# A change to a kernel

A Trainium2 kernel in raw Bass. Each change is traced through the code before it is run; then its result is given, and at the end why.

## The inputs

From the reference program:

~~~python
kernel_name = 'mk_gnn_preln_d1_gnn_r32_0dda8d'
_drawn_inputs = setup_inputs
def setup_inputs(seed: int=0):
    np.random.seed(seed)
    _w = jnp.asarray
    def _rec_inputs():
        import jax
        import jax.numpy as jnp
        _gk = jax.random.key(seed)
        x = -0.0001006 + 1 * jax.random.normal(jax.random.fold_in(_gk, 1), (3125, 96), jnp.float32)
        _s = jax.random.randint(jax.random.fold_in(_gk, 2), (50000,), 0, 3125, jnp.int32)
        _d = jax.random.randint(jax.random.fold_in(_gk, 3), (50000,), 0, 3125, jnp.int32)
        _loop = jnp.arange(3125, dtype=jnp.int32)
        src = jnp.concatenate([_s, _d, _loop])
        dst = jnp.concatenate([_d, _s, _loop])
        _o = jnp.argsort(dst, stable=True)
        src = src[_o]
        dst = dst[_o]
        edge_attr_17 = jax.random.uniform(jax.random.fold_in(_gk, 11), (103125, 17), jnp.float32, 0.0, 1)
        return (x, src, dst, edge_attr_17)
    x, src, dst, edge_attr_17 = _rec_inputs()
    def _L0_gnn_setup():
        import jax, jax.numpy as jnp
        import numpy as np
        N = 50000
        E = 25000
        D = 96
        ED = 17
        key = jax.random.key(seed)
        ks = jax.random.split(key, 12)
        x = jax.random.normal(ks[0], (N, D), dtype=jnp.float32)
        edge_index = jax.random.randint(ks[1], (2, E), 0, N, dtype=jnp.int64)
        edge_attr = jax.random.uniform(ks[2], (E, ED), dtype=jnp.float32)
        s = 1.0 / np.sqrt(ED)
        W1 = jax.random.uniform(ks[3], (D, ED), jnp.float32, -s, s)
        b1 = jax.random.uniform(ks[4], (D,), jnp.float32, -s, s)
        s = 1.0 / np.sqrt(D)
        W2 = jax.random.uniform(ks[5], (D, D), jnp.float32, -s, s)
        b2 = jax.random.uniform(ks[6], (D,), jnp.float32, -s, s)
        Ws = jax.random.uniform(ks[7], (D, D), jnp.float32, -s, s)
        bs = jax.random.uniform(ks[8], (D,), jnp.float32, -s, s)
        Wn = jax.random.uniform(ks[9], (D, D), jnp.float32, -s, s)
        bn = jax.random.uniform(ks[10], (D,), jnp.float32, -s, s)
        return {'x': x, 'edge_index': edge_index, 'edge_attr': edge_attr, 'W1': W1, 'b1': b1, 'W2': W2, 'b2': b2, 'Ws': Ws, 'bs': bs, 'Wn': Wn, 'bn': bn}
    _L0_gnn_all = _L0_gnn_setup()
    _L0_gnn_in = {k: v for k, v in _L0_gnn_all.items() if k in ('W1', 'b1', 'W2', 'b2', 'Ws', 'bs', 'Wn', 'bn')}
    del _L0_gnn_all
    return {'x': x, 'src': src, 'dst': dst, 'edge_attr_17': edge_attr_17, 'L0_gnn_W1': _L0_gnn_in['W1'], 'L0_gnn_b1': _L0_gnn_in['b1'], 'L0_gnn_W2': _L0_gnn_in['W2'], 'L0_gnn_b2': _L0_gnn_in['b2'], 'L0_gnn_Ws': _L0_gnn_in['Ws'], 'L0_gnn_bs': _L0_gnn_in['bs'], 'L0_gnn_Wn': _L0_gnn_in['Wn'], 'L0_gnn_bn': _L0_gnn_in['bn']}
def setup_inputs(seed=0):
    import zlib
    import numpy as np
    out = dict(_drawn_inputs(seed))
    spreads = {}
    factors = {}
    for name, (base, spread) in spreads.items():
        noise = np.random.default_rng([zlib.crc32(name.encode()), seed]).standard_normal(out[name].shape)
        drawn = base * np.exp(spread * noise) if base else spread * noise
        out[name] = jnp.asarray(drawn.astype(out[name].dtype))
    for name, factor in factors.items():
        out[name] = (out[name] * factor).astype(out[name].dtype)
    return out
~~~

## The kernel

This version passes the check below. Parts that the changes do not touch are left out, as marked.

~~~python
import concourse.bass as bass
from concourse import mybir
from contextlib import ExitStack
N, D, ED, E = 3125, 96, 17, 103125
P = 128
TILE = P
BLOCK = 4
HALF = 4
HTILES = BLOCK * HALF
UNIT = 2 * HALF
TILES = -(-E // TILE)
BLOCKS = -(-TILES // BLOCK)
UNITS = BLOCKS // UNIT
REST = BLOCKS - UNITS * UNIT
HALVES = -(-BLOCKS // HALF)
TPAD = HALVES * HTILES
PADS = TPAD * TILE - E
BPAD = HALVES * HALF
PEG = (3, 3)
BANKS = 2
RBUFS = 4
SLOTS = 2 * BLOCK
UPEG = sum(PEG)
PMAX = max(PEG)
WIN = 32
SWEEP = 512
SWEEPS = -(-N // SWEEP)
AGGW = SWEEPS * SWEEP
NP = 125
NC = N // NP
OWN_S, CHUNK_S, FINAL_S, STORE_S = 2, 4, 6, 7
LIMS = -(-(BLOCKS + UNIT) // UNIT)
CHUNKS = [(0, 9), (9, 17), (17, NC)]
SHARES = [(5, 4), (4, 4), (4, 4)]
assert [sum(n) for n in SHARES] == [c1 - c0 for c0, c1 in CHUNKS]
NPARTS = 3
RAW_BLOCKS = HALF
RAW = RAW_BLOCKS * BLOCK
A_PART = [0, 0, 0, 1, 1, 1, 2]
W_PART = [0, 1, 2, 0, 1, 2, 0]
KA = len(A_PART) * ED
KS = KA + NPARTS
KP = P
assert AGGW >= N + WIN and KS <= P and 0 < REST <= HALF and TILES - UNITS * UNIT * BLOCK <= HTILES - PMAX
PICKS = PMAX * TILE
PICK_ROW = TILE + 2
PICKS_LATE = 3
PAIR = 2
ROW_SLOTS = [(0, 16), (16, 28), (28, 36), (36, 48), (48, 56), (56, 72), (72, 80)]
ROW_TURNS = {4 + i: (80 + 4 * i, 84 + 4 * i) for i in range(PAIR * UNIT - 4)}
ROW_J = HTILES - PMAX - 1
ROW_TILES = [(2 * u + 1) * HTILES + ROW_J for u in range(3, UNITS, PAIR)]
ROW_GROUPS = len(ROW_TILES)
assert UNITS % PAIR == 1 and ROW_GROUPS == UNITS // PAIR - 1 and max(b for _, b in ROW_TURNS.values()) == TILE and HTILES - PMAX - ROW_J == 1
def peg_before(u, k):
    return UPEG * u + (0 if k else -PEG[0])
def peg_slices(k):
    work = [(j, c) for j in range(PEG[k]) for c in range(NC)]
    return [work[q * len(work) // HALF:(q + 1) * len(work) // HALF] for q in range(HALF)]
def peg_slot(k, q, slot):
    part = peg_slices(k)[q]
    return part[slot * len(part) // SLOTS:(slot + 1) * len(part) // SLOTS]
def picks_before(h, q):
    return HALF * (h - 1) + 1 + q
def peg_ends(k, q):
    return [j for j, c in peg_slices(k)[q] if c == NC - 1]
def peg_bank(k, j):
    return (j + k * PEG[0]) % BANKS
def peg_reuse(k, j):
    order = [peg_bank(a, b) for a in range(2) for b in range(PEG[a])] * 2
    at = UPEG + j + k * PEG[0]
    return next(d for d in range(1, at) if order[at - d] == order[at])
def gnn_layer(nc, x, src, src_rows, row_src, dst, attr, attr_rows, w1, w1_part, b1, w2, ws, wn, out):
    fp32, bf16, fp16, i32 = (mybir.dt.float32, mybir.dt.bfloat16, mybir.dt.float16, mybir.dt.int32)
    ALU = mybir.AluOpType
    ACT = mybir.ActivationFunctionType
    AX = mybir.AxisListType
    x_v = x.rearrange("(p c) f -> p c f", p=NP)
    x_rows = x.rearrange("(c p) f -> p c f", p=NP)
    h_dram = nc.dram_tensor("h_rows", [N, D], fp32, kind="Internal").ap()
    h_v = h_dram.rearrange("(p c) f -> p c f", p=NP)
    with ExitStack() as ctx:
        def sb(name, shape, dt=fp32):
            return ctx.enter_context(nc.sbuf_tensor(name, shape, dt))
        def sem(name):
            return ctx.enter_context(nc.semaphore(name))
        def bank(name, dt=fp32):
            return ctx.enter_context(nc.psum_tensor(name, [P, 2048 // mybir.dt.size(dt)], dt))
# ... lines 89 to 126 left out
        first = sb("first", [P, 1])
# ... lines 128 to 130 left out
        raw_stats = sb("raw_stats", [P, RAW, 6])
        raw_stat = sb("raw_stat", [P, 6, RAW])
        idx_sb = [sb(f"idx{k}", [P, HTILES], i32) for k in range(2)]
        srcb = [sb(f"srcb{k}", [NP, PICKS], i32) for k in range(2)]
        srcx = [sb(f"srcx{k}", [NP, PICKS], fp16) for k in range(2)]
        pick = [sb(f"pick{k}", [NP, NC, PMAX, PICK_ROW], bf16) for k in range(2)]
        nat = [sb(f"nat{k}", [P, HTILES, ED]) for k in range(2)]
        nat_r = sb("nat_r", [P, HTILES, ED])
        stack = [sb(f"stack{k}", [P, HTILES, KP], bf16) for k in range(2)]
# ... lines 140 to 142 left out
        g_sb = [sb(f"gathered{k}", [P, HTILES, D]) for k in range(2)]
# ... lines 144 to 154 left out
        ps_g = [bank(f"ps_g{k}") for k in range(BANKS)]
# ... lines 156 to 172 left out
        srcb_in = [sem(f"srcb_in{k}") for k in range(2)]
        nat_in = [sem(f"nat_in{k}") for k in range(2)]
        stackT_in = [sem(f"stackT_in{k}") for k in range(2)]
        srcx_done, pick_done, ahi_done, ar_done, amid_done, stack_done = (
            sem(n) for n in ("srcx_done", "pick_done", "ahi_done", "ar_done", "amid_done", "stack_done"))
        gathered = [sem(f"gathered_in{s}") for s in range(UNIT)]
# ... lines 179 to 182 left out
        peg_done, evac_done = sem("peg_done"), sem("evac_done")
# ... lines 184 to 187 left out
            sem("m_" + n) for n in ("nat", "idx", "gather", "t", "copy", "l1", "relu", "l2", "msg", "hot", "scat",
                                    "agg", "dst", "mask"))
        block = ctx.enter_context(nc.Block())
        def known(i):
            return isinstance(i, int)
        def wait_count(eng, s, count):
            if not (known(count) and count < 1):
                eng.wait_ge(s, count)
        def landed(u, s):
            if known(u) and u < 0:
                return 0
            k, q = s // HALF, s % HALF
            each = max(0, min(BLOCK, HTILES - PEG[k] - q * BLOCK))
            first = BLOCK if k == 0 else each
            if known(u) and u == UNITS:
                each_last = max(0, min(BLOCK, TILES - (UNITS * UNIT + s) * BLOCK))
                return 16 * (first + each * (UNITS - 1) + each_last)
            return 16 * first + 16 * each * u
        def unit_of(at):
            return PAIR * at[0] + 1 + at[1]
        def last_slot(eng, at):
            v, a = at
            if a == 0 and not (known(v) and v == 0):
                eng.wait_ge(row_copied, 16 * v)
            else:
                eng.wait_ge(gathered[UNIT - 1], 16 * v + 16 * (2 + a))
        def rows_free(eng, v):
            eng.wait_ge(row_idx_in, 16 * v + 16)
            eng.nop(nofuse=True)
            if known(v):
                eng.wait_ge(h_out, 32 * len(CHUNKS))
            else:
                eng.wait_ge(row_copied, 16 * v)
            eng.nop(nofuse=True)
        def row_numbers(engine, part):
            return nc.values_load_multi_w_load_instructions(
                row_idx[0:1, part[0]:part[1]], engines=[engine], min_val=0, max_val=N - 1,
                skip_runtime_bounds_check_because="node numbers of the edge list are below N")[1]
        def row_gathers(eng, part, rows):
            for p, r in zip(range(*part), rows):
                eng.dma_start(row_sb[p:p + 1, :], h_dram[bass.ds(r, 1), :]).then_inc(rows_in, 16)
        def next_block(u, s):
            return (u, s + 1) if s < UNIT - 1 else (u + 1, 0)
        def flag_on(eng):
            eng.wait_ge(flag_ready, 1)
            return eng.value_load(misfits[0:1, 0:1], min_val=0, max_val=TPAD * TILE)
        assert max(c for k in range(2) for j, c in peg_slices(k)[0]) < NC * (HALF - 1) // HALF
        NODE_TASKS = -(-NC // 4)
        NODE_EARLY = 5
        assert 2 < NODE_EARLY < NODE_TASKS <= NODE_EARLY + 2
# ... lines 238 to 243 left out
        def _(sp):
# ... lines 245 to 248 left out
            def load_attr(u, k):
                h = 2 * u + k
                wait_count(sp, ar_done, h - 1)
                sp.dma_start(nat[k][:, :, :], attr[h]).then_inc(nat_in[k], 16)
            def load_half(u, k, at=None, parts=(None, None), first=None):
                h = 2 * u + k
                wait_count(sp, srcx_done, h - 1)
                if not (known(u) and h == 0):
                    last_tiles = src_rows[bass.ds(h * HTILES + HTILES - PMAX, PMAX), :]
                    sp.dma_start(srcb[k][:, :], last_tiles.rearrange("t e -> (t e)").unsqueeze(0)
                                 .broadcast_to([NP, PICKS])).then_inc(srcb_in[k], 16)
                if not known(u) or u > 0:
                    load_attr(u + k, 1 - k)
                if parts[0] is not None:
                    row_gathers(sp, parts[0], row_numbers(mybir.EngineType.SP, parts[0]))
                for q in range(HALF):
                    if at is not None and HALF * k + q == UNIT - 1:
                        last_slot(sp, at)
                    else:
                        wait_count(sp, gathered[HALF * k + q], landed(u - 1, HALF * k + q))
                    sp.nop(nofuse=True)
                sp.dma_start(idx_sb[k][:, :], src[h]).then_inc(idx_in[k], 16)
# ... lines 271 to 274 left out
            def deliver(v, k, j):
                u = PAIR * v + 1
                sp.wait_ge(rows_in, 16 * TILE * v)
                sp.nop(nofuse=True)
                sp.wait_ge(msg_done, HALF * (2 * u + k - 1))
                sp.nop(nofuse=True)
                sp.dma_start(g_sb[k][:, j, :], row_sb[:, :]).then_inc(row_copied, 16)
            def transpose(u, k):
                h = 2 * u + k
                sp.wait_ge(stack_done, h + 1)
                sp.nop(nofuse=True)
                wait_count(sp, l1_done, HALF * (h - 1))
                sp.nop(nofuse=True)
                sp.dma_start_transpose(stackT[k][:, :, :], stack[k][:, :, :].rearrange("p t f -> p (t f)")
                                       ).then_inc(stackT_in[k], 16)
# ... lines 290 to 310 left out
            def pair(v):
                u = unit_of((v, 0))
                transpose(u, 1)
                if not (known(v) and v == 0):
                    deliver(v, 1, ROW_J)
                rows = not (known(v) and v == ROW_GROUPS)
                slots = ROW_SLOTS if rows else [None] * len(ROW_SLOTS)
                if rows:
                    sp.dma_start(row_idx[:, :], row_src[:, bass.ds(TILE * v, TILE)]).then_inc(row_idx_in, 16)
                load_half(u + 1, 0, (v, 0), (None, slots[0]), first=v if rows else None)
                transpose(u + 1, 0)
                load_half(u + 1, 1, (v, 0), slots[1:3])
                transpose(u + 1, 1)
                load_half(u + 2, 0, (v, 1), slots[3:5])
                transpose(u + 2, 0)
                load_half(u + 2, 1, (v, 1), slots[5:7])
# ... lines 327 to 338 left out
                def load_tile(t):
                    wait_count(sp, m_gather, 16 * t)
                    sp.dma_start(idx_one[:, :], src_rows[bass.ds(t, 1), :].rearrange("t p -> p t")
                                 ).then_inc(m_idx, 16)
                    wait_count(sp, m_t, t)
                    sp.dma_start(nat_one[:, :], attr_rows[bass.ds(t * TILE, TILE), :]).then_inc(m_nat, 16)
# ... lines 345 to 352 left out
        def _(pool):
            pool.memset(ones[:, :], 1.0).then_inc(ones_set, 1)
            pool.iota(diff[:, :], [[1, P]], base=0, channel_multiplier=-1).then_inc(iota_set, 1)
            pool.iota(first_i[:, :], [[1, 1]], base=0, channel_multiplier=NC).then_inc(iota_set, 1)
            pool.iota(iota_i[:, :], [[1, SWEEP]], base=0, channel_multiplier=0).then_inc(iota_set, 1)
            pool.iota(lim_i[:, :], [[NP, LIMS], [0, UNIT]], base=-NP, channel_multiplier=0).then_inc(iota_set, 1)
            def gather(u, k, tiles, rows=h_dram):
                pool.wait_ge(idx_in[k], 16 * u + 16)
                wait_count(pool, msg_done, HALF * (2 * u + k - 1))
                pool.nop(nofuse=True)
                for j in range(tiles):
                    pool.indirect_dma_start(
                        g_sb[k][:, j, :], None, rows[:, :],
                        bass.IndirectOffsetOnAxis(ap=idx_sb[k][:, j:j + 1], axis=0)
                    ).then_inc(gathered[HALF * k + j // BLOCK], 16)
            gather(0, 0, HTILES, rows=x)
            pool.wait_ge(h_out, 32 * len(CHUNKS))
            gather(0, 1, HTILES - PEG[1])
            with pool.Fori(1, 1 + PAIR) as u:
                gather(u, 0, HTILES - PEG[0])
                gather(u, 1, HTILES - PEG[1])
            with pool.Fori(1 + PAIR, UNITS, PAIR) as u:
                gather(u, 0, HTILES - PEG[0])
                gather(u, 1, HTILES - PEG[1] - 1)
                gather(u + 1, 0, HTILES - PEG[0])
                gather(u + 1, 1, HTILES - PEG[1])
            gather(UNITS, 0, TILES - UNITS * UNIT * BLOCK)
            with pool.If(flag_on(pool) > 0):
                pool.wait_ge(msg_done, BLOCKS)
                def gather_tile(t):
                    wait_count(pool, m_msg, t)
                    pool.wait_ge(m_idx, 16 * t + 16)
                    pool.nop(nofuse=True)
                    pool.indirect_dma_start(
                        g_sb[0][:, 0, :], None, h_dram[:, :],
                        bass.IndirectOffsetOnAxis(ap=idx_one[:, :], axis=0)).then_inc(m_gather, 16)
                gather_tile(0)
                with pool.Fori(1, TILES) as t:
# ... lines 391 to 394 left out
            def attr_hi(u, k):
                act.wait_ge(nat_in[k], 16 * u + 16)
                wait_count(act, stackT_in[k], 16 * u)
                a.copy(stack[k][:, :, 0:3 * ED].rearrange("p t (n f) -> p t n f", n=3),
                       nat[k][:, :, :].unsqueeze(2).broadcast_to([P, HTILES, 3, ED])).then_inc(ahi_done, 1)
            def attr_mid(u, k):
                act.wait_ge(ar_done, 2 * u + k + 1)
                a.copy(stack[k][:, :, 3 * ED:6 * ED].rearrange("p t (n f) -> p t n f", n=3),
                       nat_r[:, :, :].unsqueeze(2).broadcast_to([P, HTILES, 3, ED])).then_inc(amid_done, 1)
# ... lines 404 to 426 left out
            def relu(u, s):
                b = UNIT * u + s
                act.wait_ge(l1_done, b + 1)
                wait_count(act, l2_done, b + 1 - RBUFS)
                a.activation(r_sb[s % RBUFS][0:D, :], ps_l1[s % 2][0:D, :], ACT.Relu).then_inc(relu_done, 1)
            def own_copy(c):
                act.wait_ge(l2_done, UNIT * c + FINAL_S)
                a.copy(own_chunk[:, :], hT[:, bass.ds(c * NP, NP)]).then_inc(own_done, 1)
            def store(c):
                act.wait_ge(fin_done, c + 1)
                act.dma_start(out[bass.ds(c * NP, NP), :], fin_sb[:, :]).then_inc(row_io, 16)
            def node_evacuate(i):
                act.wait_ge(node_ps, i + 1)
                n = min(4, NC - 4 * i)
                a.copy(hT_v[:, :, 4 * i:4 * i + n],
                       ps_g[i % 2][0:D, 0:n * NP].rearrange("p (c n) -> p n c", c=n)).then_inc(node_sb, 1)
            def turn(u, s, last=False, part=None):
                k, q = s // HALF, s % HALF
                early = known(u) and u == 0 and s < HALF
                if part is not None:
                    rows = row_numbers(mybir.EngineType.Activation, part)
                if not (last and s == REST - 1):
                    relu(*next_block(u, s))
                if early and s + 1 < RAW_BLOCKS:
                    raw_normalize(s + 1)
                if q == 1 and not last:
                    attr_hi(u + 1, k)
                if q == 2 and not last:
                    attr_mid(u + 1, k)
                if s == OWN_S and not (known(u) and u == 0):
                    own_copy(u - 1)
                if s == STORE_S and not (known(u) and u == 0):
                    store(u - 1)
                if part is not None:
                    row_gathers(act, part, rows)
            def raw_normalize(q):
                for j in range(q * BLOCK, (q + 1) * BLOCK):
                    last = a.activation(g_sb[0][:, j, :], g_sb[0][:, j, :], ACT.Relu, bias=raw_stat[:, 0, j:j + 1],
                                        scale=raw_stat[:, 3, j:j + 1])
                last.then_inc(raw_done, 1)
# ... lines 467 to 484 left out
            def pair(v):
                u = unit_of((v, 0))
                for i in range(PAIR * UNIT):
                    rows = not (known(v) and v == ROW_GROUPS)
                    if rows and i == min(ROW_TURNS):
                        rows_free(act, v)
                    turn(u + i // UNIT, i % UNIT, part=ROW_TURNS.get(i) if rows else None)
# ... lines 492 to 501 left out
                def tile_step(t):
                    act.wait_ge(m_t, t + 1)
                    wait_count(act, m_l1, t)
                    a.copy(natT_one[:, :], one_t).then_inc(m_copy, 1)
                    act.wait_ge(m_l1, t + 1)
                    wait_count(act, m_l2, t)
                    a.activation(r_sb[0][0:D, 0:TILE], one_l1, ACT.Relu,
                                 bias=b1_sb[:, 0:1]).then_inc(m_relu, 1)
# ... lines 510 to 513 left out
        def _(pe):
# ... lines 515 to 520 left out
            def node_task(i):
                wait_count(pe, node_sb, i - 1)
                for c in range(min(4, NC - 4 * i)):
                    last = nc.tensor.transpose(ps_g[i % 2][0:D, c * NP:(c + 1) * NP], h_sb[:, 4 * i + c, :],
                                               ident[0:NP, 0:NP])
                last.then_inc(node_ps, 1)
# ... lines 527 to 533 left out
            def final(c):
                pe.wait_ge(own_done, c + 1)
                mm(ps_fin, own_chunk[:, :], ws_sb[:, :], start=True, stop=False)
                if known(c) and c == NC - 1:
                    pe.wait_ge(agg_done, BLOCKS)
                    mm(ps_fin, aggT[:, c * NP:(c + 1) * NP], wn_sb[:, :], start=False, stop=True).then_inc(fin_ps, 1)
                else:
                    pe.wait_ge(chunk_done, c + 1)
                    mm(ps_fin, agg_chunk[:, :], wn_sb[:, :], start=False, stop=True).then_inc(fin_ps, 1)
            def layer1(u, s):
                b = UNIT * u + s
                k, q = s // HALF, s % HALF
                if q == 0:
                    pe.wait_ge(stackT_in[k], 16 * u + 16)
                wait_count(pe, relu_done, b - 1)
                mm(ps_l1[s % 2][0:D, :], w1_s[:, :],
                   stackT[k][0:KS, q * BLOCK:(q + 1) * BLOCK, :].rearrange("k t e -> k (t e)"),
                   start=True, stop=True).then_inc(l1_done, 1)
            def layer2(u, s, j):
                b = UNIT * u + s
                if j == 0:
                    pe.wait_ge(relu_done, b + 1)
                    wait_count(pe, msg_done, b - 1)
                    if s == FINAL_S - 1 and not (known(u) and u == 0):
                        final(u - 1)
                    if known(u) and u == 1 and s == HALF:
                        pe.wait_ge(outside_ready, 1)
                        for i in range(2):
                            total = mm(ps_count, outside[:, i:i + 1], ones[:, 0:1], start=(i == 0), stop=(i == 1))
                        total.then_inc(count_ps, 1)
                last = mm(ps_l2[s % 2][:, j * D:(j + 1) * D], r_sb[s % RBUFS][:, j * TILE:(j + 1) * TILE],
                          w2_sb[:, :], start=True, stop=True)
                if j == BLOCK - 1:
                    last.then_inc(l2_done, 1)
            def scatter(u, s, j):
                b = UNIT * u + s
                if j == 0:
                    pe.wait_ge(msg_done, b + 1)
                    pe.wait_ge(hot_done, b + 1)
                    wait_count(pe, agg_done, b - 1)
                last = mm(ps_ag[s % 2][0:D, 0:WIN], msg[s % 2][:, j, :], hot[s % 2][:, j, :],
                          start=(j == 0), stop=(j == BLOCK - 1))
                if j == BLOCK - 1:
                    last.then_inc(scat_done, 1)
            def gather(u, s, slot):
                k, q = s // HALF, s % HALF
                if q == 0 and slot == 0:
                    pe.wait_ge(pick_done, picks_before(2 * u + k, HALF - 1))
                if q == 1 and slot == 0:
                    pe.wait_ge(pick_done, picks_before(2 * u + k, HALF))
                for j, c in peg_slot(k, q, slot):
                    ps = ps_g[peg_bank(k, j)]
                    if c == 0:
                        wait_count(pe, evac_done, peg_before(u, k) + j - peg_reuse(k, j) + 1)
                    at = PMAX - PEG[k] + j
                    last = mm(ps[:, 0:NPARTS * D], pick[k][:, c, at, 0:TILE],
                              h_part[:, c].rearrange("p n f -> p (n f)"), start=(c == 0), stop=(c == NC - 1))
                    if c == NC - 1:
                        last.then_inc(peg_done, 1)
            def turn(u, s, last=False):
                early = known(u) and u == 0 and s < HALF
                if not (last and s == REST - 1):
                    layer1(*next_block(u, s))
                for j in range(BLOCK):
                    if not (known(u) and UNIT * u + s < 1):
                        layer2(*((u, s - 1) if s >= 1 else (u - 1, s + UNIT - 1)), j)
                    if not (early or last):
                        gather(u, s, j)
                for j in range(BLOCK):
                    if not (known(u) and UNIT * u + s < 2):
                        scatter(*((u, s - 2) if s >= 2 else (u - 1, s + UNIT - 2)), j)
                    if not (early or last):
                        gather(u, s, BLOCK + j)
            for s in range(UNIT):
                if s == 0:
                    layer1(0, 0)
                if s == HALF:
                    pe.wait_ge(h_parts, 1)
                    pe.wait_ge(node_sb, NODE_TASKS)
                turn(0, s)
            for s in range(UNIT):
                turn(1, s)
            with pe.Fori(2, UNITS) as u:
                for s in range(UNIT):
                    turn(u, s)
            for s in range(REST):
                turn(UNITS, s, last=True)
            for j in range(BLOCK):
# ... lines 622 to 652 left out
        def _(dve):
            v = nc.vector
            steps = [0]
            def step(ins):
                steps[0] += 1
                ins.then_inc(v_step, 1)
                dve.wait_ge(v_step, steps[0])
            def attr_r(u, k):
                h = 2 * u + k
                dve.wait_ge(ahi_done, h + 1)
                wait_count(dve, amid_done, h)
                wait_count(dve, stack_done, h)
                v.tensor_tensor(nat_r[:, :, :], nat[k][:, :, :], stack[k][:, :, 0:ED],
                                ALU.subtract).then_inc(ar_done, 1)
            def attr_lo(u, k):
                h = 2 * u + k
                dve.wait_ge(amid_done, h + 1)
                v.tensor_tensor(stack[k][:, :, 6 * ED:7 * ED], nat_r[:, :, :], stack[k][:, :, 3 * ED:4 * ED],
                                ALU.subtract).then_inc(stack_done, 1)
# ... lines 672 to 714 left out
            dve.wait_ge(base_ps, 1)
            v.tensor_scalar(base_b[:, :], ps_l2[0][:, 0:BPAD], 0.0, None, ALU.max).then_inc(base_read, 1)
            dve.wait_ge(base_read, 1)
            step(v.tensor_copy(base_i[:, :], base_b[0:1, :]))
# ... lines 719 to 721 left out
            def src_offsets(u, k):
                h = 2 * u + k
                dve.wait_ge(srcb_in[k], 16 * (u + k))
                wait_count(dve, pick_done, picks_before(h - 1, 0))
                v.tensor_scalar(srcx[k][:, :], srcb[k][:, :], first[0:NP, 0:1], None,
                                ALU.subtract).then_inc(srcx_done, 1)
                dve.wait_ge(srcx_done, h + 1)
            def picks(u, k, q, part):
                h = 2 * u + k
                if q == 0 and part == 0:
                    wait_count(dve, peg_done, peg_before(u - 1, k) + PEG[k])
                cols = slice((PMAX - PEG[k]) * TILE, PICKS)
                c0, c1 = NC * q // HALF, NC * (q + 1) // HALF
                mid = c1 - PICKS_LATE
                for c in range(mid, c1) if part else range(c0, mid):
                    last = v.tensor_scalar(pick[k][:, c, PMAX - PEG[k]:PMAX, 0:TILE],
                                           srcx[k][:, cols].rearrange("p (j e) -> p j e", e=TILE), float(c), None,
                                           ALU.is_equal)
                if part:
                    last.then_inc(pick_done, 1)
            def message(u, s, pos=None):
                b, k, q = UNIT * u + s, s // HALF, s % HALF
                dve.wait_ge(l2_done, b + 1)
                if pos is not None and s == UNIT - 1:
                    last_slot(dve, pos)
                else:
                    dve.wait_ge(gathered[s], landed(u, s))
                if q == HALF - 1:
                    wait_count(dve, evac_done, peg_before(u, k) + PEG[k])
                wait_count(dve, scat_done, b - 1)
                if s == FINAL_S - 1 and not (known(u) and u == 0):
                    finish(u - 1)
                if known(u) and u == 0 and s < RAW_BLOCKS:
                    dve.wait_ge(raw_done, s + 1)
                if known(u) and u == 1 and s == HALF:
                    dve.wait_ge(count_ps, 1)
                    dve.wait_ge(early_sum, 1)
                    v.tensor_scalar(misfits[:, :], ps_count, float(-PADS), n_early[:, 0:1],
                                    ALU.add, ALU.add).then_inc(flag_ready, 1)
                v.tensor_tensor(msg[s % 2][:, :, :],
                                ps_l2[s % 2][:, 0:BLOCK * D].rearrange("p (j f) -> p j f", j=BLOCK),
                                g_sb[k][:, q * BLOCK:(q + 1) * BLOCK, :], ALU.mult).then_inc(msg_done, 1)
            def evacuate(u, k, j):
                dve.wait_ge(peg_done, peg_before(u, k) + j + 1)
                wait_count(dve, msg_done, HALF * (2 * u + k))
                v.tensor_reduce(g_sb[k][:, HTILES - PEG[k] + j, :],
                                ps_g[peg_bank(k, j)][:, 0:NPARTS * D].rearrange("p (n f) -> p f n", n=NPARTS),
                                AX.X, ALU.add).then_inc(evac_done, 1)
            def one_hot(u, s):
                b = UNIT * u + s
                wait_count(dve, scat_done, b - 1)
                v.tensor_tensor(hot[s % 2][:, :, :],
                                local[:, bass.ds(b * BLOCK, BLOCK)].unsqueeze(2).broadcast_to([P, BLOCK, WIN]),
                                iota_f[:, 0:WIN].unsqueeze(1).broadcast_to([P, BLOCK, WIN]),
                                ALU.is_equal).then_inc(hot_done, 1)
            def window(u, s):
                return dve.value_load(base_i[0:1, bass.ds(UNIT * u + s, 1)], min_val=0, max_val=N - 1)
            def aggregate(u, s, at):
                b = UNIT * u + s
                dve.wait_ge(scat_done, b + 1)
                wait_count(dve, agg_done, b)
                win = aggT[:, bass.ds(at, WIN)]
                v.tensor_tensor(win, win, ps_ag[s % 2][0:D, 0:WIN], ALU.add).then_inc(agg_done, 1)
            def turn(u, s, last=False, pos=None):
                k, q = s // HALF, s % HALF
                if pos is not None and s == 0:
                    pos = (pos[0], 0) if pos[1] else (pos[0] - 1, 1) if not known(u) or u > 1 else None
                nu, nk = (u, 1) if s < HALF else (u + 1, 0)
                pu, ps = (u, s - 1) if s else (u - 1, UNIT - 1)
                qu, qs = (u, s - 2) if s >= 2 else (u - 1, s + UNIT - 2)
                adds = not (known(u) and UNIT * u + s < 2)
                before = not (known(u) and UNIT * u + s == 0)
                more = not last and not (known(u) and u == UNITS)
                eu, ek, eq = (u, k, q - 1) if q else (u, 0, HALF - 1) if k else (u - 1, 1, HALF - 1)
                if q == 0:
                    for j in peg_ends(ek, eq) if not known(eu) or 0 < 2 * eu + ek else []:
                        evacuate(eu, ek, j)
                if before:
                    message(pu, ps, pos)
                if q == 0 and more:
                    src_offsets(nu, nk)
                if before:
                    one_hot(pu, ps)
                if more:
                    picks(nu, nk, q, 0)
                if adds:
                    at = window(qu, qs)
                if more:
                    picks(nu, nk, q, 1)
                if s == CHUNK_S + 1 and not (known(u) and u == 0):
                    dve.wait_ge(chunk_done, u)
                if adds:
                    aggregate(qu, qs, at)
                if s == CHUNK_S and not (known(u) and u == 0):
                    chunk(u - 1)
                if 0 < q < HALF - 1:
                    for j in peg_ends(k, q) if not (last or known(u) and 2 * u + k == 0) else []:
                        evacuate(u, k, j)
                if q == 2 and more:
                    attr_r(u + 1, k)
                if q == 3 and more:
                    attr_lo(u + 1, k)
                if known(u) and u == 1 and s == 1:
                    late_destinations()
            def chunk(c):
                dve.wait_ge(agg_done, UNIT * c + UNIT + CHUNK_S - 1)
                dve.wait_ge(l2_done, UNIT * c + FINAL_S)
                v.tensor_copy(agg_chunk[:, :], aggT[:, bass.ds(c * NP, NP)]).then_inc(chunk_done, 1)
            def finish(c):
                dve.wait_ge(fin_ps, c + 1)
                dve.wait_ge(row_io, 32 + 16 * c)
                v.scalar_tensor_tensor(fin_sb[:, :], ps_fin, 0.0, x_sb[:, bass.ds(c, 1), :].rearrange("p c f -> p (c f)"),
                                       ALU.max, ALU.add).then_inc(fin_done, 1)
            def raw_statistics():
                tiles = slice(0, RAW)
# ... lines 837 to 888 left out
            def pair(n):
                for a in range(PAIR):
                    for s in range(UNIT):
                        turn(unit_of((n, a)), s, pos=(n, a))
# ... lines 893 to 906 left out
                def mask(ins):
                    masks[0] += 1
                    ins.then_inc(m_mask, 1)
                    dve.wait_ge(m_mask, masks[0])
# ... lines 911 to 943 left out
def kernel(x, src, dst, edge_attr_17, L0_gnn_W1, L0_gnn_b1, L0_gnn_W2, L0_gnn_b2, L0_gnn_Ws, L0_gnn_bs,
# ... lines 945 to 948 left out
    def padded(a, fill):
        a = np.asarray(a)
        return np.concatenate([a, np.full((PADS, *a.shape[1:]), fill, a.dtype)])
    def by_half(a, fill, more=0):
        a = padded(a, fill)
        a = np.concatenate([a, np.full((more * HTILES * TILE, *a.shape[1:]), fill, a.dtype)])
        return np.ascontiguousarray(a.reshape(HALVES + more, HTILES, TILE, *a.shape[1:]).swapaxes(1, 2))
    src_rows, dst_h = padded(src, 0).reshape(TPAD, TILE), by_half(dst, -1)
# ... lines 957 to 975 left out
    args = [nc.dram_tensor(n, a.shape, mybir.dt.from_np(a.dtype), kind="ExternalInput").ap()
            for n, a in arrays.items()]
    out = nc.dram_tensor("out_rows", [N, D], mybir.dt.float32, kind="ExternalOutput").ap()
# ... lines 979 to 982 left out
~~~

## The check

Each version is built for the chip and then run in the instruction-level simulator with its race detector on. The run must end, and the outputs must be finite and agree with the reference within bounds. A version can fail by a data race, a semaphore race, a deadlock, NaN or inf, wrong values, a read of memory that it has not written, or a refusal by the build. The simulator fills memory that was never written with NaN and refuses most reads of bytes that still belong to an earlier tile.

## Change 1, to the kernel above

~~~diff
--- before.py
+++ after.py
@@ -16,12 +16,11 @@
 TPAD = HALVES * HTILES
 PADS = TPAD * TILE - E
 BPAD = HALVES * HALF
-PEG = (3, 3)
+PEG = 3
+PEGS = (3, 4)
 BANKS = 2
 RBUFS = 4
 SLOTS = 2 * BLOCK
-UPEG = sum(PEG)
-PMAX = max(PEG)
 WIN = 32
 SWEEP = 512
 SWEEPS = -(-N // SWEEP)
@@ -41,35 +40,50 @@
 KA = len(A_PART) * ED
 KS = KA + NPARTS
 KP = P
-assert AGGW >= N + WIN and KS <= P and 0 < REST <= HALF and TILES - UNITS * UNIT * BLOCK <= HTILES - PMAX
-PICKS = PMAX * TILE
+assert AGGW >= N + WIN and KS <= P and 0 < REST <= HALF and TILES - UNITS * UNIT * BLOCK <= HTILES - max(PEGS)
 PICK_ROW = TILE + 2
 PICKS_LATE = 3
 PAIR = 2
 ROW_SLOTS = [(0, 16), (16, 28), (28, 36), (36, 48), (48, 56), (56, 72), (72, 80)]
 ROW_TURNS = {4 + i: (80 + 4 * i, 84 + 4 * i) for i in range(PAIR * UNIT - 4)}
-ROW_J = HTILES - PMAX - 1
+ROW_J = HTILES - PEG - 1
 ROW_TILES = [(2 * u + 1) * HTILES + ROW_J for u in range(3, UNITS, PAIR)]
 ROW_GROUPS = len(ROW_TILES)
-assert UNITS % PAIR == 1 and ROW_GROUPS == UNITS // PAIR - 1 and max(b for _, b in ROW_TURNS.values()) == TILE and HTILES - PMAX - ROW_J == 1
-def peg_before(u, k):
-    return UPEG * u + (0 if k else -PEG[0])
-def peg_slices(k):
-    work = [(j, c) for j in range(PEG[k]) for c in range(NC)]
+assert UNITS % PAIR == 1 and ROW_GROUPS == UNITS // PAIR - 1 and max(b for _, b in ROW_TURNS.values()) == TILE and PEGS == (PEG, BLOCK) and ROW_J % BLOCK == 0
+PAIR_PEG = 2 * PAIR * PEG + 1
+def known(i):
+    return isinstance(i, int)
+def place(u):
+    return (u - 1) // PAIR, (u - 1) % PAIR
+def before(at):
+    return (at[0], at[1] - 1) if at[1] else (at[0] - 1, PAIR - 1)
+def behind(at):
+    return (at[0], at[1] + 1) if at[1] < PAIR - 1 else (at[0] + 1, 0)
+def peg(at, k):
+    return PEGS[1] if at[1] == k == 1 and not (known(at[0]) and at[0] < 0) else PEG
+def peg_before(at, k):
+    n, a = at
+    return 0 if known(n) and n < 0 else PAIR_PEG * n + PEG * (1 + 2 * a + k)
+def peg_after(at, k):
+    n, a = at
+    return 0 if known(n) and n < 0 and (n, a, k) != (-1, 1, 1) else peg_before(at, k) + peg(at, k)
+def peg_slices(at, k):
+    work = [(j, c) for j in range(peg(at, k)) for c in range(NC)]
     return [work[q * len(work) // HALF:(q + 1) * len(work) // HALF] for q in range(HALF)]
-def peg_slot(k, q, slot):
-    part = peg_slices(k)[q]
-    return part[slot * len(part) // SLOTS:(slot + 1) * len(part) // SLOTS]
+def peg_slot(at, k, q, slot):
+    part, idle = peg_slices(at, k)[q], int(at[1] == k == q == 0)
+    n = SLOTS - idle
+    return part[(slot - idle) * len(part) // n:(slot - idle + 1) * len(part) // n] if slot >= idle else []
 def picks_before(h, q):
     return HALF * (h - 1) + 1 + q
-def peg_ends(k, q):
-    return [j for j, c in peg_slices(k)[q] if c == NC - 1]
-def peg_bank(k, j):
-    return (j + k * PEG[0]) % BANKS
-def peg_reuse(k, j):
-    order = [peg_bank(a, b) for a in range(2) for b in range(PEG[a])] * 2
-    at = UPEG + j + k * PEG[0]
-    return next(d for d in range(1, at) if order[at - d] == order[at])
+def peg_ends(at, k, q):
+    return [j for j, c in peg_slices(at, k)[q] if c == NC - 1]
+def peg_bank(at, k, j):
+    n, a = at
+    first = 1 if known(n) and n < 0 else 0
+    return (PEG * (2 * a + k) + first + j) % BANKS
+def peg_reuse(at, k, j):
+    return 1 if at[1] == k == j == 0 else BANKS
 def gnn_layer(nc, x, src, src_rows, row_src, dst, attr, attr_rows, w1, w1_part, b1, w2, ws, wn, out):
     fp32, bf16, fp16, i32 = (mybir.dt.float32, mybir.dt.bfloat16, mybir.dt.float16, mybir.dt.int32)
     ALU = mybir.AluOpType
@@ -131,9 +145,9 @@
         raw_stats = sb("raw_stats", [P, RAW, 6])
         raw_stat = sb("raw_stat", [P, 6, RAW])
         idx_sb = [sb(f"idx{k}", [P, HTILES], i32) for k in range(2)]
-        srcb = [sb(f"srcb{k}", [NP, PICKS], i32) for k in range(2)]
-        srcx = [sb(f"srcx{k}", [NP, PICKS], fp16) for k in range(2)]
-        pick = [sb(f"pick{k}", [NP, NC, PMAX, PICK_ROW], bf16) for k in range(2)]
+        srcb = [sb(f"srcb{k}", [NP, PEGS[k] * TILE], i32) for k in range(2)]
+        srcx = [sb(f"srcx{k}", [NP, PEGS[k] * TILE], fp16) for k in range(2)]
+        pick = [sb(f"pick{k}", [NP, NC, PEGS[k], PICK_ROW], bf16) for k in range(2)]
         nat = [sb(f"nat{k}", [P, HTILES, ED]) for k in range(2)]
         nat_r = sb("nat_r", [P, HTILES, ED])
         stack = [sb(f"stack{k}", [P, HTILES, KP], bf16) for k in range(2)]
@@ -188,8 +202,6 @@
             sem("m_" + n) for n in ("nat", "idx", "gather", "t", "copy", "l1", "relu", "l2", "msg", "hot", "scat",
                                     "agg", "dst", "mask"))
         block = ctx.enter_context(nc.Block())
-        def known(i):
-            return isinstance(i, int)
         def wait_count(eng, s, count):
             if not (known(count) and count < 1):
                 eng.wait_ge(s, count)
@@ -197,8 +209,10 @@
             if known(u) and u < 0:
                 return 0
             k, q = s // HALF, s % HALF
-            each = max(0, min(BLOCK, HTILES - PEG[k] - q * BLOCK))
+            each = max(0, min(BLOCK, HTILES - PEG - q * BLOCK))
             first = BLOCK if k == 0 else each
+            if s == UNIT - 1:
+                return 16 * first + 16 * each * min(u, 1)
             if known(u) and u == UNITS:
                 each_last = max(0, min(BLOCK, TILES - (UNITS * UNIT + s) * BLOCK))
                 return 16 * (first + each * (UNITS - 1) + each_last)
@@ -207,10 +221,10 @@
             return PAIR * at[0] + 1 + at[1]
         def last_slot(eng, at):
             v, a = at
-            if a == 0 and not (known(v) and v == 0):
+            if a == 0 and known(v) and v == 0:
+                eng.wait_ge(gathered[UNIT - 1], landed(1, UNIT - 1))
+            elif a == 0:
                 eng.wait_ge(row_copied, 16 * v)
-            else:
-                eng.wait_ge(gathered[UNIT - 1], 16 * v + 16 * (2 + a))
         def rows_free(eng, v):
             eng.wait_ge(row_idx_in, 16 * v + 16)
             eng.nop(nofuse=True)
@@ -231,7 +245,8 @@
         def flag_on(eng):
             eng.wait_ge(flag_ready, 1)
             return eng.value_load(misfits[0:1, 0:1], min_val=0, max_val=TPAD * TILE)
-        assert max(c for k in range(2) for j, c in peg_slices(k)[0]) < NC * (HALF - 1) // HALF
+        assert max(c for at in ((0, 0), (0, 1)) for k in range(2) for j, c in peg_slices(at, k)[0] if peg(at, k) == PEG
+                   ) < NC * (HALF - 1) // HALF
         NODE_TASKS = -(-NC // 4)
         NODE_EARLY = 5
         assert 2 < NODE_EARLY < NODE_TASKS <= NODE_EARLY + 2
@@ -254,9 +269,9 @@
                 h = 2 * u + k
                 wait_count(sp, srcx_done, h - 1)
                 if not (known(u) and h == 0):
-                    last_tiles = src_rows[bass.ds(h * HTILES + HTILES - PMAX, PMAX), :]
+                    last_tiles = src_rows[bass.ds(h * HTILES + HTILES - PEGS[k], PEGS[k]), :]
                     sp.dma_start(srcb[k][:, :], last_tiles.rearrange("t e -> (t e)").unsqueeze(0)
-                                 .broadcast_to([NP, PICKS])).then_inc(srcb_in[k], 16)
+                                 .broadcast_to([NP, PEGS[k] * TILE])).then_inc(srcb_in[k], 16)
                 if not known(u) or u > 0:
                     load_attr(u + k, 1 - k)
                 if parts[0] is not None:
@@ -367,15 +382,16 @@
                     ).then_inc(gathered[HALF * k + j // BLOCK], 16)
             gather(0, 0, HTILES, rows=x)
             pool.wait_ge(h_out, 32 * len(CHUNKS))
-            gather(0, 1, HTILES - PEG[1])
-            with pool.Fori(1, 1 + PAIR) as u:
-                gather(u, 0, HTILES - PEG[0])
-                gather(u, 1, HTILES - PEG[1])
+            gather(0, 1, HTILES - PEG)
+            gather(1, 0, HTILES - PEG)
+            gather(1, 1, HTILES - PEG)
+            gather(2, 0, HTILES - PEG)
+            gather(2, 1, HTILES - PEGS[1])
             with pool.Fori(1 + PAIR, UNITS, PAIR) as u:
-                gather(u, 0, HTILES - PEG[0])
-                gather(u, 1, HTILES - PEG[1] - 1)
-                gather(u + 1, 0, HTILES - PEG[0])
-                gather(u + 1, 1, HTILES - PEG[1])
+                gather(u, 0, HTILES - PEG)
+                gather(u, 1, HTILES - PEG - 1)
+                gather(u + 1, 0, HTILES - PEG)
+                gather(u + 1, 1, HTILES - PEGS[1])
             gather(UNITS, 0, TILES - UNITS * UNIT * BLOCK)
             with pool.If(flag_on(pool) > 0):
                 pool.wait_ge(msg_done, BLOCKS)
@@ -575,22 +591,23 @@
                           start=(j == 0), stop=(j == BLOCK - 1))
                 if j == BLOCK - 1:
                     last.then_inc(scat_done, 1)
-            def gather(u, s, slot):
+            def gather(u, s, slot, at):
                 k, q = s // HALF, s % HALF
                 if q == 0 and slot == 0:
                     pe.wait_ge(pick_done, picks_before(2 * u + k, HALF - 1))
-                if q == 1 and slot == 0:
+                if q == 1 and slot == 0 and peg(at, k) == PEG:
                     pe.wait_ge(pick_done, picks_before(2 * u + k, HALF))
-                for j, c in peg_slot(k, q, slot):
-                    ps = ps_g[peg_bank(k, j)]
+                for j, c in peg_slot(at, k, q, slot):
+                    ps = ps_g[peg_bank(at, k, j)]
+                    if q == 0 and c == NC * (HALF - 1) // HALF:
+                        pe.wait_ge(pick_done, picks_before(2 * u + k, HALF))
                     if c == 0:
-                        wait_count(pe, evac_done, peg_before(u, k) + j - peg_reuse(k, j) + 1)
-                    at = PMAX - PEG[k] + j
-                    last = mm(ps[:, 0:NPARTS * D], pick[k][:, c, at, 0:TILE],
+                        wait_count(pe, evac_done, peg_before(at, k) + j - peg_reuse(at, k, j) + 1)
+                    last = mm(ps[:, 0:NPARTS * D], pick[k][:, c, PEGS[k] - peg(at, k) + j, 0:TILE],
                               h_part[:, c].rearrange("p n f -> p (n f)"), start=(c == 0), stop=(c == NC - 1))
                     if c == NC - 1:
                         last.then_inc(peg_done, 1)
-            def turn(u, s, last=False):
+            def turn(u, s, last=False, at=None):
                 early = known(u) and u == 0 and s < HALF
                 if not (last and s == REST - 1):
                     layer1(*next_block(u, s))
@@ -598,24 +615,26 @@
                     if not (known(u) and UNIT * u + s < 1):
                         layer2(*((u, s - 1) if s >= 1 else (u - 1, s + UNIT - 1)), j)
                     if not (early or last):
-                        gather(u, s, j)
+                        gather(u, s, j, at)
                 for j in range(BLOCK):
                     if not (known(u) and UNIT * u + s < 2):
                         scatter(*((u, s - 2) if s >= 2 else (u - 1, s + UNIT - 2)), j)
                     if not (early or last):
-                        gather(u, s, BLOCK + j)
+                        gather(u, s, BLOCK + j, at)
             for s in range(UNIT):
                 if s == 0:
                     layer1(0, 0)
                 if s == HALF:
                     pe.wait_ge(h_parts, 1)
                     pe.wait_ge(node_sb, NODE_TASKS)
-                turn(0, s)
-            for s in range(UNIT):
-                turn(1, s)
-            with pe.Fori(2, UNITS) as u:
-                for s in range(UNIT):
-                    turn(u, s)
+                turn(0, s, at=place(0))
+            def pair(n):
+                for a in range(PAIR):
+                    for s in range(UNIT):
+                        turn(unit_of((n, a)), s, at=(n, a))
+            pair(0)
+            with pe.Fori(1, UNITS // PAIR) as n:
+                pair(n)
             for s in range(REST):
                 turn(UNITS, s, last=True)
             for j in range(BLOCK):
@@ -726,15 +745,16 @@
                 v.tensor_scalar(srcx[k][:, :], srcb[k][:, :], first[0:NP, 0:1], None,
                                 ALU.subtract).then_inc(srcx_done, 1)
                 dve.wait_ge(srcx_done, h + 1)
-            def picks(u, k, q, part):
-                h = 2 * u + k
+            def picks(u, k, q, part, at):
+                count = peg(at, k)
                 if q == 0 and part == 0:
-                    wait_count(dve, peg_done, peg_before(u - 1, k) + PEG[k])
-                cols = slice((PMAX - PEG[k]) * TILE, PICKS)
+                    wait_count(dve, peg_done, peg_after(before(at), k))
+                rows = slice(PEGS[k] - count, PEGS[k])
+                cols = slice(rows.start * TILE, rows.stop * TILE)
                 c0, c1 = NC * q // HALF, NC * (q + 1) // HALF
                 mid = c1 - PICKS_LATE
                 for c in range(mid, c1) if part else range(c0, mid):
-                    last = v.tensor_scalar(pick[k][:, c, PMAX - PEG[k]:PMAX, 0:TILE],
+                    last = v.tensor_scalar(pick[k][:, c, rows, 0:TILE],
                                            srcx[k][:, cols].rearrange("p (j e) -> p j e", e=TILE), float(c), None,
                                            ALU.is_equal)
                 if part:
@@ -747,7 +767,7 @@
                 else:
                     dve.wait_ge(gathered[s], landed(u, s))
                 if q == HALF - 1:
-                    wait_count(dve, evac_done, peg_before(u, k) + PEG[k])
+                    wait_count(dve, evac_done, peg_after(pos or place(0), k))
                 wait_count(dve, scat_done, b - 1)
                 if s == FINAL_S - 1 and not (known(u) and u == 0):
                     finish(u - 1)
@@ -761,11 +781,11 @@
                 v.tensor_tensor(msg[s % 2][:, :, :],
                                 ps_l2[s % 2][:, 0:BLOCK * D].rearrange("p (j f) -> p j f", j=BLOCK),
                                 g_sb[k][:, q * BLOCK:(q + 1) * BLOCK, :], ALU.mult).then_inc(msg_done, 1)
-            def evacuate(u, k, j):
-                dve.wait_ge(peg_done, peg_before(u, k) + j + 1)
+            def evacuate(u, at, k, j):
+                dve.wait_ge(peg_done, peg_before(at, k) + j + 1)
                 wait_count(dve, msg_done, HALF * (2 * u + k))
-                v.tensor_reduce(g_sb[k][:, HTILES - PEG[k] + j, :],
-                                ps_g[peg_bank(k, j)][:, 0:NPARTS * D].rearrange("p (n f) -> p f n", n=NPARTS),
+                v.tensor_reduce(g_sb[k][:, HTILES - peg(at, k) + j, :],
+                                ps_g[peg_bank(at, k, j)][:, 0:NPARTS * D].rearrange("p (n f) -> p f n", n=NPARTS),
                                 AX.X, ALU.add).then_inc(evac_done, 1)
             def one_hot(u, s):
                 b = UNIT * u + s
@@ -784,39 +804,45 @@
                 v.tensor_tensor(win, win, ps_ag[s % 2][0:D, 0:WIN], ALU.add).then_inc(agg_done, 1)
             def turn(u, s, last=False, pos=None):
                 k, q = s // HALF, s % HALF
+                at = pos or place(0)
                 if pos is not None and s == 0:
                     pos = (pos[0], 0) if pos[1] else (pos[0] - 1, 1) if not known(u) or u > 1 else None
                 nu, nk = (u, 1) if s < HALF else (u + 1, 0)
                 pu, ps = (u, s - 1) if s else (u - 1, UNIT - 1)
                 qu, qs = (u, s - 2) if s >= 2 else (u - 1, s + UNIT - 2)
                 adds = not (known(u) and UNIT * u + s < 2)
-                before = not (known(u) and UNIT * u + s == 0)
+                inside = not (known(u) and UNIT * u + s == 0)
+                pat = at if s < HALF else behind(at)
+                four = peg(at, k) == PEGS[1] and not last
                 more = not last and not (known(u) and u == UNITS)
-                eu, ek, eq = (u, k, q - 1) if q else (u, 0, HALF - 1) if k else (u - 1, 1, HALF - 1)
+                eu, ek, eat = (u, 0, at) if k else (u - 1, 1, before(at))
                 if q == 0:
-                    for j in peg_ends(ek, eq) if not known(eu) or 0 < 2 * eu + ek else []:
-                        evacuate(eu, ek, j)
-                if before:
+                    for j in peg_ends(eat, ek, HALF - 1) if not known(eu) or 0 < 2 * eu + ek else []:
+                        evacuate(eu, eat, ek, j)
+                if inside:
                     message(pu, ps, pos)
+                if q and four:
+                    for j in peg_ends(at, k, q - 1):
+                        evacuate(u, at, k, j)
                 if q == 0 and more:
                     src_offsets(nu, nk)
-                if before:
+                if inside:
                     one_hot(pu, ps)
                 if more:
-                    picks(nu, nk, q, 0)
+                    picks(nu, nk, q, 0, pat)
                 if adds:
-                    at = window(qu, qs)
+                    win = window(qu, qs)
                 if more:
-                    picks(nu, nk, q, 1)
+                    picks(nu, nk, q, 1, pat)
                 if s == CHUNK_S + 1 and not (known(u) and u == 0):
                     dve.wait_ge(chunk_done, u)
                 if adds:
-                    aggregate(qu, qs, at)
+                    aggregate(qu, qs, win)
                 if s == CHUNK_S and not (known(u) and u == 0):
                     chunk(u - 1)
-                if 0 < q < HALF - 1:
-                    for j in peg_ends(k, q) if not (last or known(u) and 2 * u + k == 0) else []:
-                        evacuate(u, k, j)
+                if 0 < q < HALF - 1 and not four:
+                    for j in peg_ends(at, k, q) if not (last or known(u) and 2 * u + k == 0) else []:
+                        evacuate(u, at, k, j)
                 if q == 2 and more:
                     attr_r(u + 1, k)
                 if q == 3 and more:
~~~

### Trace

1. The hunks in order.
 - Constants: `PEG = 3`, `PEGS = (3, 4)`; `UPEG`, `PMAX` and `PICKS` go; `ROW_J` and two asserts are rewritten.
 - Helpers take a place `at = (n, a)`: `peg`, `peg_before`, `peg_after`, slices, slots, `peg_bank`, `peg_reuse`.
 - Buffers: `srcb[1]`, `srcx[1]` and `pick[1]` grow from 3 to 4 tiles.
 - `known` moves to module level. `landed` and `last_slot` change their targets for `gathered[7]`.
 - SP: `load_half` fetches `PEGS[k]` tiles into `srcb[k]`.
 - Pool: units 1 and 2 are unrolled; even units from 2 on gather 12 tiles for k=1.
 - PE: `gather` waits, banks `ps_g`, and loops over pairs.
 - DVE: `picks`, `message`, `evacuate`, `turn`.

2. Constants. TILES=806, BLOCKS=202, UNITS=25, REST=2. `ROW_J`=12, and 12 % 4 = 0. 806-800=6 <= 12. The asserts on PEGS and ROW_GROUPS (11) hold. In the `peg_slices` assert only three-tile halves count: 75 items, q=0 holds items 0..17, so c <= 17 < 18. The build-time checks pass.

3. Tile counting. `place(0)` = (-1, 1), so unit 0 has `peg`=3. Unit 0 k=1 takes indices 0..2. `peg_before((n,a),k)` = 13n + 3(1+2a+k): unit 1 gives 3 and 6, unit 2 gives 9 and 12. Unit 2 k=1 has four tiles, 12..15, and unit 3 k=0 starts at 13+3=16. After unit 24: 13*11+12+4 = 159 = 3+12*13. `peg_after((-1,1),1)`=3 and `peg_after((-1,1),0)`=0. The counts are continuous.

4. Banks, in order: unit 0 k=1 has 10+j, so 0,1,0; unit 1 k=0: 0,1,0; k=1: 1,0,1; unit 2 k=0: 0,1,0; k=1 (9+j): 1,0,1,0; unit 3 k=0: 0,1,0. The only repeat is at each k=0 of a=0, where `peg_reuse` returns 1. Index 3 waits for evac_done >= 3, index 16 for >= 16. The second tile there (index 4, bank 1) last shared its bank three back, and its wait with 2 is >= 3, stronger than needed and already met. Elsewhere banks alternate and 2 is exact. Unit 0's first tiles use banks freed by `pe.wait_ge(node_sb, NODE_TASKS)`. No matmul meets a read on its bank.

5. Picks feeding the matmuls. `picks_before(h, 3)` = 4h. The old assert (q=0 stays below c=18) fits a count holding one early increment, so 4h means picks q=0..2 and 4h+1 all four. That early increment is in the left-out part; the printed users agree with it. A four-tile half has 100 items, 25 per quarter, so q=0 runs c=0..24. Does it read c >= 18 too early? `if q == 0 and c == NC * (HALF - 1) // HALF:` waits for 4h+1 at c=18. q=1 needs no further wait, since PE is in order.

6. Can that wait lock? Picks q=3 of unit u k=1 are issued in DVE turn (u,3), after `message(u,2)`, whose `l2_done` comes from PE turn (u,3). PE waits in turn (u,4). The need points backward only.

7. Overwriting `pick[k]`. `peg_after(before(at), k)`: for unit 2 k=1, `before((0,1))`=(0,0), 6+3=9, all of unit 1 k=1. For unit 1 k=0, `pat = behind((-1,1))`=(0,0), and the wait is 0, right because unit 0 k=0 uses no picks. For n in a loop, `before((n,0))`=(n-1,1) is not known, so `peg`=4, correct. The column range: three-tile halves of k=1 write rows 1..3 and read `PEGS[k] - peg(at, k) + j` = 1+j; four-tile halves write and read rows 0..3. `srcb[1]` loads the last 4 tiles, so rows and columns align. No unwritten pick is read.

8. Evacuation in the four-tile half. `peg_ends` gives [0],[1],[2],[3] for q=0..3. DVE evacuates j=0,1,2 at q=1,2,3 through `if q and four`, and j=3 at the next turn's q=0 through `peg_ends(eat, ek, HALF - 1)`. `and not four` keeps the older branch from repeating it. Order of evac_done: 11 (at turn q=0), 12, 13, 14, 15, matching the indices. PE j=2 in turn q=2 needs evac_done 13, given in DVE turn q=1 after `message(u,4)`, whose layer 2 runs in PE turn q=1. j=3 likewise looks one turn back.

9. The tight place: PE turn (3,0) needs 16 evacuations before index 16. DVE turn (3,0) starts with that evacuation, which waits only for peg_done 16, issued at the end of PE turn (2,7), and old messages. It precedes `message(2,7)`. PE's `layer2(2,7,0)` comes first in slot 0, which `idle` leaves without a gather; its msg_done wait covers only messages through block 5. No cycle.

10. Who writes `g_sb[1][:, 12, :]`? Unit 0: Pool with 13 tiles. Unit 1: `gather(1, 1, HTILES - PEG)`, 13. Unit 2 and later even units: evacuation j=0. Odd units from 3: `deliver`. `evacuate` waits msg_done >= 4(2u+1), past `message(u-1,7)`, which itself waited for delivery. `deliver` waits for 4*2u messages, so the even unit's reading is over. All writers are ordered.

11. `gathered[7]`: increments come only from units 0 and 1, 32 in all. `last_slot((0,0))` waits `landed(1,7)` = 16+16 = 32; `landed(0,7)` = 16. Even units from 2 on wait on nothing there: does `message(2,7)` read early? `wait_count(dve, evac_done, peg_after(...))` with pos (0,1) gives 12+4=16, and all of tiles 12..15 are evacuated. For SP the removed wait guarded `idx_sb[1]`; block 7 of an even unit from 2 on has no gathers, and slots 4 to 6 are still waited. `min(u, 1)` with a register u would fail, but in-loop calls for slot 7 go to `last_slot`.

12. The tail. DVE turn (25,0) needs the place (12,0) for `before(at)`=(11,1) and j=3. The call itself lies in left-out lines. The old code would have waited for 16+16*24=400 on `gathered[7]`, with only 224 ever posted, if `pos` were None there; so a place is passed. It then evacuates index 158 and waits for 159. PE's `turn(UNITS, s, last=True)` has at=None but never calls `gather`.

13. PE's pair loop: `pair(0)` runs units 1 and 2, `Fori(1, 12)` units 3..24. The u==1 special case stays static. In DVE, `before` is now the function and the local flag is `inside`; `at` is no longer overwritten by `window`, which is `win`. Names resolve in the printed lines; left-out uses cannot be checked.

14. Space: `pick[1]` +6500 bytes, `srcb[1]` +512, `srcx[1]` +256, about 7.1 KiB per partition. The total cannot be formed; the printed buffers leave room below the ≈208 KiB that the Trainium skill gives as usable. The new operands are old forms with one more row, legal on VectorE and TensorE.

15. Forecast. No fault was found. The riskiest access is the evacuated tile 12 of an even unit, read by `message(u,7)` without a gather wait; `peg_after(pos or place(0), k)` closes it. What remains is space and left-out lines. A pass is expected.

Verdict before the run: it passes the check (chance of passing: 87 in 100).

### Result

The version passed the check. It also gave the right result on a Trainium2 chip.

## Why change 1 passed

A near version failed with a data race:

~~~text
RaceCondition: Single-core race (core 0)
READ(pick1) without proper synchronization with prior op WRITE(pick1) which is DVE instruction #306, but this READ is only synchronized with DVE instructions through #305.
Prior Instruction I-5876 : DVE TensorScalarPtr out=[dt.bfloat16@pick1_set+9360:[[13000, 125], [130, 4], [1, 128]]] in=[dt.float16@srcx1_set:[[512, 125], [1, 512]], 18] op0=AluOpType.is_equal reverse0=False op1=AluOpType.bypass reverse1=False apply_transpose=False is_tensor_scalar_addr=False is_scalar_tensor_tensor=False is_tensor_tensor_scan=False negate_second_output=False 
[cut]
~~~

From that version to this one:

~~~diff
--- before.py
+++ after.py
@@ -596,8 +596,10 @@
                 if q == 0 and slot == 0:
                     pe.wait_ge(pick_done, picks_before(2 * u + k, HALF - 1))
-                if q == 1 and slot == 0:
+                if q == 1 and slot == 0 and peg(at, k) == PEG:
                     pe.wait_ge(pick_done, picks_before(2 * u + k, HALF))
                 for j, c in peg_slot(at, k, q, slot):
                     ps = ps_g[peg_bank(at, k, j)]
+                    if q == 0 and c == NC * (HALF - 1) // HALF:
+                        pe.wait_ge(pick_done, picks_before(2 * u + k, HALF))
                     if c == 0:
                         wait_count(pe, evac_done, peg_before(at, k) + j - peg_reuse(at, k, j) + 1)
~~~

A four-tile half spreads `peg_slices` over 100 items, 25 per quarter, so its quarter q=0 reads every column c from 0 to 24 of `pick[1]`. Three-tile halves reach only c=17 in q=0. DVE writes columns 18 to 24 in picks quarter q=3, and only that quarter's end raises `pick_done` to `picks_before(2 * u + k, HALF)`. The entry wait, `picks_before(2 * u + k, HALF - 1)`, is one count short of it.

The line that keeps this right is the wait under `if q == 0 and c == NC * (HALF - 1) // HALF:`, met at c=18 before the matmul.

The near version lacked it and held the last wait until q=1. Its message names the write `pick1_set+9360`; each column holds 4*130=520 elements, so 9360 is c=18, with scalar 18 and four tiles. The read is synchronized only through DVE #305, while that write is #306. The message as cut does not print the reading instruction; it is likely PE's q=0 matmul at c=18.

Dropping the q=1 wait for four-tile halves is safe, since the same count was already waited for in q=0. The rule that decides, that a read on another engine needs a wait covering the write it reads, comes from the message together with the counts in the code.

The trace in hindsight. The forecast was right. Step 5 decided it: it put c=0..24 in q=0 and closed the read at c=18 with the new wait; step 6 showed that this earlier wait cannot lock. Step 5 took the early `pick_done` increment from left-out code, and step 12 inferred the tail's place the same way. Step 14's room for about 7.1 KiB was a guess, as its total could not be formed. The pass settles the space doubt and shows no fault from the two left-out lines. The closing step named tile 12 of an even unit as riskiest; the near run points instead at the access of step 5.

To carry over. When a producer writes a buffer in quarters and the share of work per consumer quarter changes, recompute the highest index each consumer quarter reads, and place the wait for the last producer quarter before the first read past the earlier ones.
